# A change to a kernel

A Trainium2 kernel in raw Bass. Each change is traced through the code before it is run; then its result is given, and at the end why.

## The inputs

From the reference program:

~~~python
kernel_name = 'mk_seq_postln_d2_jaxref_r8_a5a202'
~~~

The reference program's inputs, by name, type and shape:

~~~text
L0_attn_x: float32 [1, 2048, 128]
L0_attn_wq: float32 [128, 128]
L0_attn_bq: float32 [128]
L0_attn_wk: float32 [128, 128]
L0_attn_bk: float32 [128]
L0_attn_wv: float32 [128, 128]
L0_attn_bv: float32 [128]
L0_attn_wo: float32 [128, 128]
L0_attn_bo: float32 [128]
L0_ffn_ln_gamma: float32 [128]
L0_ffn_ln_beta: float32 [128]
L0_ffn_router_w: float32 [8, 128]
L0_ffn_gate_up_w: float32 [8, 768, 128]
L0_ffn_down_w: float32 [8, 128, 384]
L0_ffn_shared_gate_up_w: float32 [256, 128]
L0_ffn_shared_down_w: float32 [128, 128]
L1_attn_gamma: float32 [128]
L1_attn_w_qkv: float32 [3072, 128]
L1_attn_w_out: float32 [128, 1024]
L1_ffn_ln1_w: float32 [128]
L1_ffn_ln1_b: float32 [128]
L1_ffn_ln2_w: float32 [128]
L1_ffn_ln2_b: float32 [128]
L1_ffn_conv_w: float32 [128, 1, 3]
L1_ffn_attn_w: float32 [128, 384]
L1_ffn_proj_w: float32 [128, 128]
L1_ffn_router_w: float32 [128, 4]
L1_ffn_expert_wv: float32 [4, 128, 1024]
L1_ffn_expert_proj: float32 [4, 512, 128]
~~~

## The kernel

This version passes the check below. Parts that the changes do not touch are left out, as marked.

~~~python
from contextlib import ExitStack
import concourse.bass as bass
from concourse import mybir
F32 = mybir.dt.float32
BF16 = mybir.dt.bfloat16
I32 = mybir.dt.int32
ALU = mybir.AluOpType
ACT = mybir.ActivationFunctionType
AX = mybir.AxisListType
P = 128
T = 2048
NT = T // P
BLK = 512
NB = T // BLK
TPB = BLK // P
PARTS = ((0, 8), (8, 16))
TABLE_TILES = max(hi - lo for lo, hi in PARTS)
HEADS, HD = 16, 8
NPACK = 4
HPP = HEADS // NPACK
TERMS = 3
PAIRS = HEADS // 2
HALF = 64
K_TERM = (0, 0, 1, 1, 0, 2)
Q_TERM = (0, 1, 0, 1, 2, 0)
PROD = len(K_TERM) * HD
SHIFT0 = PROD
ROWS = PROD + TERMS
LN_EPS = 1e-5
BIG_HEADS, BIG_HD = 8, 128
# ... lines 31 to 35 left out
class Core:
    def __init__(self, nc, stack):
        self.nc, self.used = nc, []
        self.psum = stack.enter_context(nc.psum_tensor("psum", [P, 8, BLK], F32))
    def sb(self, stack, name, shape, dt=F32):
        return stack.enter_context(self.nc.sbuf_tensor(name, shape, dt))
    def sem(self, stack, name):
        self.used.append(self.nc.alloc_semaphore(name))
        return self.used[-1]
# ... lines 45 to 48 left out
def start_counts(eng, *sems):
    for s in sems:
        eng.sem_inc(s, START)
class Chain:
    def __init__(self, eng, sem):
        self.eng, self.sem, self.n = eng, sem, 0
    def link(self, ins):
        self.n += 1
        ins.then_inc(self.sem, 1)
# ... lines 58 to 63 stand in the diff
FINISH = 5
TURN_AFTER = 3
SETS = ((0, 2, 4, 6), (1, 3, 5, 7))
NU = 2 * len(SETS)
EARLY = 2
class Plan:
    def __init__(self, causal, order, beyond):
        self.causal, self.order = causal, order
        self.operands = [("k", 0), ("q", order[0])] + [("k", n) for n in range(1, NB)] + [("q", n) for n in order[1:]]
        self.packs = [(qb, p) for qb in order for p in range(NPACK)]
        self.steps = [(P_, kt) for P_, (qb, p) in enumerate(self.packs) for kt in range(self.key_tiles(qb))]
        self.first = {}
        for s, (pk, kt) in enumerate(self.steps):
# ... lines 77 to 79 left out
        for s in range(len(self.steps)):
            begin.append(begin[-1] + HPP * (0.11 + 0.00085 * (BLK - self.first_col(s))))
# ... lines 82 to 106 left out
        self.last_max = max(u for u, row in enumerate(self.halves) if row)
        self.halves[self.last_max + TURN_AFTER].append(("turn", len(self.packs) - 1))
        self.ring = [("project", s, j) for s in range(2) for j in range(2)]
        for s, mine in enumerate(self.lead):
# ... lines 111 to 116 left out
        for n, item in enumerate(self.ring):
# ... lines 118 to 128 left out
    def bank(self, entry):
        return S_BANK + self.place_of[entry] % S_SLOTS
    def lay(self, ahead):
# ... lines 132 to 138 left out
        lead[2 + NB] += left[:half]
        lead[3 + NB] += left[half:]
# ... lines 141 to 151 left out
    def chunks(self, qb):
        return qb + 1 if self.causal else NB
# ... lines 154 to 180 left out
def small_head_stage(core, tag, src_T, w, bias, cs, arrived, KS, QS, V, place, kbias, OT, causal, order, beyond,
                     tokens, opening, later, front):
    nc, ps = core.nc, core.psum
    scale = float(HD) ** -0.5
    plan = Plan(causal, order, beyond)
    NS, NPK, NOP = len(plan.steps), len(plan.packs), len(plan.operands)
# ... lines 187 to 192 stand in the diff
        sem = lambda n: core.sem(st, f"{tag}_{n}")
        sb = lambda n, s, dt=F32: core.sb(st, f"{tag}_{n}", s, dt)
        t1, t2 = (front.N[:, a:a + 2 * TPB, :].rearrange("p (u t) c -> p u (t c)", u=2) for a in (0, 2 * TPB))
        terms = sb("terms", [P, 2, TERMS, BLK], BF16)
        OD = sb("OD", [P, NPACK, BLK])
        num, den, rden = sb("num", [P, 2, BLK]), sb("den", [P, BLK]), sb("rden", [P, BLK])
        mx = sb("mx", [P, 2, TPB, HPP, NB])
        mxr, mrest = sb("mxr", [P, 2, TPB, HPP]), sb("mrest", [P, TPB, HPP])
        mterm = sb("mterm", [P, 2, TPB, HPP, TERMS], BF16)
        mrow = sb("mrow", [TR, 2, BLK], BF16)
# ... lines 203 to 212 stand in the diff
        sums_in, inverse_ready, inverse_out, inverse_in = (
# ... lines 214 to 221 stand in the diff
        def wait_slot(eng, n):
            item = plan.ring[n]
            if item[0] == "project":
                eng.wait_ge(turned, 2 * item[1] + item[2] + 1)
            elif item[0] == "turn":
                wait_row(eng, item[1])
            else:
                eng.wait_ge(max_done, plan.scores_before[n] + 1)
        def wait_row(eng, pk):
            if pk == 0:
                eng.wait_ge(row_first, 1)
            else:
                eng.wait_ge(row_ready, pk)
        def wait_bank(eng, entry):
# ... lines 236 to 239 left out
            if what == "exp":
                eng.wait_ge(exp_done, of + 1)
            else:
                wait_row(eng, of)
# ... lines 244 to 248 left out
        def wait_shift(eng, pk):
            p, k = pk % NPACK, pk // NPACK
            eng.wait_ge(shift_in[p], 16 * HPP * (k + 1))
        def wait_copies(eng, s, v):
            by_scalar, by_vector = plan.copies(s, v)
# ... lines 254 to 264 stand in the diff
                if tokens:
                    opening.sync(sp)
                    sp.dma_start(tokens[0][:, :, :], tokens[1]).then_inc(tokens_in, 16)
                later(sp)
                def shift(pk):
                    qb, p = plan.packs[pk]
                    wait_row(sp, pk)
                    for j in range(HPP):
                        r = HALF * (j % 2) + SHIFT0
                        sp.dma_start(QS[r:r + TERMS, 2 * p + j // 2, q_cols(qb, 0, BLK)],
                                     mrow[TERMS * j:TERMS * (j + 1), pk % 2, :]).then_inc(shift_in[p], 16)
                def gather(pk):
                    p, k = pk % NPACK, pk // NPACK
                    sp.wait_ge(od_done, pk + 1)
                    if k < NB - 1:
                        if k:
                            sp.wait_ge(finished, k)
                        for j in range(HPP):
# ... lines 283 to 290 stand in the diff
                    if k:
                        sp.wait_ge(inverse_ready, k)
                    sp.dma_start(denc[:, :], sums[k * HEADS:(k + 1) * HEADS, :].rearrange("h (c q) -> (h c) q", c=HD)).then_inc(sums_in, 16)
                def spread_inverse(k):
                    mine = inverse[k * HEADS:(k + 1) * HEADS, :]
                    sp.wait_ge(inverse_ready, k + 1)
                    sp.dma_start(mine.rearrange("h (c q) -> (h c) q", c=HD), rdenc[:, :]).then_inc(inverse_out, 16)
                    sp.wait_ge(inverse_out, 16 * (k + 1))
                    if k:
                        sp.wait_ge(finished, k)
                    for h in range(HEADS):
                        sp.dma_start(rden[h * HD:(h + 1) * HD, :],
                                     mine[h:h + 1, :].broadcast_to([HD, BLK])).then_inc(inverse_in, 16)
                todo = [(plan.due[pk][0], 0, pk) for pk in range(NPK)]
                todo += [(plan.first[pk + 1] + 1.5, 1, pk) for pk in range(NPK)]
                todo += [(plan.first[NPACK * (k + 1)] + 2, 2, k) for k in range(NB - 1)]
                todo += [(plan.first[NPACK * (k + 1)] + FINISH + 0.2, 3, k) for k in range(NB - 1)]
                for _, what, n in sorted(todo):
                    (shift, gather, spread_sums, spread_inverse)[what](n)
# ... lines 310 to 316 stand in the diff
            def _(pool):
# ... lines 318 to 323 stand in the diff
                    pool.tensor_tensor(t1[:, u, :], t1[:, u, :], t2[:, u, :], ALU.add).then_inc(rot, 1)
                def split_rest(s):
                    u = s % 2
                    pool.wait_ge(hi, s + 1)
                    pool.tensor_tensor(t2[:, u, :], t1[:, u, :], terms[:, u, 0, :], ALU.subtract).then_inc(rest, 1)
                def split_low(s):
                    u = s % 2
# ... lines 331 to 337 stand in the diff
                    split_rest(s)
# ... lines 339 to 345 stand in the diff
                    if pk >= 2:
                        wait_row(pool, pk - 2)
                    pool.tensor_copy(mterm[:, u, :, :, 0], mxr[:, u, :, :]).then_inc(split_step, 1)
# ... lines 349 to 356 left out
                    if pk == NPK - 1:
                        for n in front.early:
                            front.power(pool, n)
                    if pk == 2 and tokens:
                        pool.wait_ge(tokens_in, 16)
                        front.add_bias(pool)
                    for k in range(NB - 1):
                        if pk == (NPK - 1 if causal and k == NB - 2 else NPACK * (k + 1) + 1):
                            for p in range(NPACK):
                                pool.wait_ge(gathered[p], 16 * 2 * HPP * (k + 1))
                            pool.wait_ge(inverse_in, 16 * HEADS * (k + 1))
                            pool.tensor_tensor(OT[:, q_cols(order[k], 0, BLK)], num[:, 0, :], rden[:, :], ALU.mult).then_inc(finished, 1)
# ... lines 369 to 372 left out
            def _(pe):
# ... lines 374 to 387 left out
                def values(g):
# ... lines 389 to 392 left out
                    for i in range(TPB):
                        t = g * TPB + i
                        mm = pe.matmul(ps[:, 4 + g, i * P:(i + 1) * P], src_T[:, t * P:(t + 1) * P],
                                       w["wv"][:, :], start=True, stop=True)
                    mm.then_inc(v_ready, 1)
                def place_set(s, v):
# ... lines 399 to 405 left out
                    else:
                        pe.wait_ge(v_done, NB)
                    for t in range(TERMS):
                        for i, u in enumerate(SETS[v]):
                            rows = slice(32 * i, 32 * (i + 1))
                            mm = pe.matmul(ps[:, 4 + i, :], place[rows, which, t, u, :],
                                           terms[rows, s % 2, t, :], start=(t == 0), stop=(t == TERMS - 1))
                            if t == TERMS - 1 and i % 2:
                                mm.then_inc(place_ready, 1)
                def mask(banks, cols, neg, ready, each):
                    for m in range(2):
                        for half in range(2):
                            rows = slice(HALF * half, HALF * (half + 1))
                            mm = pe.matmul(ps[:, banks[half], cols], core.ident2[rows, m, :], neg[rows, m, :],
                                           start=False, stop=(m == 1), skip_group_check=True)
                            if m == 1 and (each or half == 1):
                                mm.then_inc(ready, 1)
                def turn(pk, bank):
# ... lines 424 to 426 left out
                    for qt in range(TPB):
                        mm = pe.matmul(ps[0:TR, bank, qt * P:(qt + 1) * P],
# ... lines 429 to 431 left out
                def max_item(item):
                    if item in plan.place_of:
                        wait_bank(pe, item)
                        turn(item[1], plan.bank(item)).then_inc(s_ready, 1)
# ... lines 436 to 445 left out
                    for half in range(2):
                        rows = slice(HALF * half, HALF * half + PROD)
                        mm = pe.matmul(ps[:, 2 * slot + half, 0:width], QS[rows, 2 * p + i, q_cols(qb, qt * P, P)],
# ... lines 449 to 452 left out
                    else:
                        mm.then_inc(max_ready, 1)
                def score(s, i):
# ... lines 456 to 461 left out
                    for half in range(2):
                        entry = ("exp", e0 + half)
                        wait_bank(pe, entry)
                        rows = slice(HALF * half, HALF * half + ROWS)
                        mm = pe.matmul(ps[:, plan.bank(entry), c:BLK], KS[rows, 2 * p + i, kt * P:(kt + 1) * P],
                                       QS[rows, 2 * p + i, q_cols(qb, c, BLK - c)], start=True, stop=not diagonal,
                                       skip_group_check=True)
                        if not diagonal:
                            mm.then_inc(s_ready, 1)
# ... lines 471 to 473 left out
                def product(s, half):
# ... lines 475 to 477 left out
                    if half == 0:
                        if s == 0:
                            pe.wait_ge(bank_zeroed, 1)
                        if kt == 0 and pk:
                            pe.wait_ge(od_done, pk)
                        pe.wait_ge(exp_done, HPP * (s + 1))
# ... lines 484 to 486 left out
                    for j in range(HPP):
                        e = HPP * s + j
                        mm = pe.matmul(ps[32 * j:32 * j + 2 * HD, AV_BANK, a:b], V[:, kt, HPP * p + j, :],
                                       probs(e, a, b), start=(kt == 0 and half == 0), stop=last,
                                       skip_group_check=True)
                    if half == 1:
                        mm.then_inc(av_done, 1)
                def early(k):
                    if k == front.WHEN["project"][0]:
                        pe.wait_ge(max_done, MAXIMA)
                    for n in front.early:
                        if k == front.WHEN["project"][n]:
                            pe.wait_ge(finished, n + 1)
# ... lines 500 to 536 left out
                        if s >= 1:
                            product(s - 1, half)
                        early(2 * s + half - plan.last_max)
                for half in range(2):
# ... lines 541 to 546 stand in the diff
                    act.wait_ge(rot, s + 1)
                    if s >= 2:
                        act.wait_ge(place_ready, NU * (s - 1))
                    act.activation(terms[:, s % 2, 0, :], t1[:, s % 2, :], ACT.Copy).then_inc(hi, 1)
# ... lines 551 to 560 left out
                def od_copy(pk):
                    p, k = pk % NPACK, pk // NPACK
                    act.wait_ge(av_done, plan.first[pk + 1])
                    if k:
                        act.wait_ge(gathered[p], 16 * 2 * HPP * k)
                    act.activation(OD[:, p, :], ps[:, AV_BANK, :], ACT.Copy).then_inc(od_done, 1)
# ... lines 567 to 578 left out
                def exponential(s, j):
                    c, entry = plan.first_col(s), ("exp", HPP * s + j)
# ... lines 581 to 583 left out
                    act.activation(probs(HPP * s + j, c, BLK), ps[:, plan.bank(entry), c:BLK],
                                   ACT.Exp, scale=scale).then_inc(exp_done, 1)
                def row_copy(pk):
# ... lines 587 to 590 left out
                    act.activation(mrow[:, pk % 2, :], ps[0:TR, plan.bank(entry), :], ACT.Copy).then_inc(row_ready, 1)
                for s in range(NS):
# ... lines 593 to 599 left out
                        for i in range(2):
                            if front.top2 and 2 * s + half - plan.last_max == front.WHEN["exps"][i]:
                                front.exponential(act, 0, i)
# ... lines 603 to 610 stand in the diff
                    which, n = plan.operands[s]
                    if j == 0:
                        dve.wait_ge(*arrived["cs"][n])
# ... lines 614 to 619 left out
                    if bias:
                        dve.scalar_tensor_tensor(out=t[:, s % 2, :], in0=src, scalar=bias[name][:, 0:1],
                                                 in1=by, op0=ALU.add, op1=ALU.mult).then_inc(turned, 1)
                    else:
                        dve.tensor_tensor(t[:, s % 2, :], src, by, ALU.mult).then_inc(turned, 1)
# ... lines 625 to 631 left out
                def values(g):
                    dve.wait_ge(v_ready, g + 1)
                    dst = V[:, g * TPB:(g + 1) * TPB, :, 0:HD]
                    src = ps[:, 4 + g, :].rearrange("p (t h d) -> p t h d", h=HEADS, d=HD)
                    if bias:
                        add = bias["bv"][:, :].rearrange("p (h d) -> p h d", d=HD).unsqueeze(1).broadcast_to([P, TPB, HEADS, HD])
                        dve.tensor_tensor(dst, src, add, ALU.add).then_inc(v_done, 1)
                    else:
                        dve.tensor_copy(dst, src).then_inc(v_done, 1)
# ... lines 641 to 660 left out
                def invert(k):
                    dve.wait_ge(sums_in, 16 * (k + 1))
                    if k:
# ... lines 664 to 682 stand in the diff
                    mine = plan.lead[s]
                    if s + 2 < NOP:
                        turn(s + 2, 0)
# ... lines 686 to 698 left out
                for s in range(NS):
                    for item in plan.halves[2 * s] + plan.halves[2 * s + 1]:
                        max_item(item)
                    for k in range(NB - 1):
                        if s == plan.first[NPACK * (k + 1)] + FINISH:
# ... lines 704 to 706 left out
def routing(dve, act_pair, chain, lg, prob, cand, pick, rank, small, top2):
# ... lines 708 to 712 left out
    def step(ins):
        chain.link(ins)
        chain.settle()
    def first_of(values, top, out):
        step(dve.tensor_tensor(cand[:, :, :], values, wide(top), ALU.is_equal))
        step(dve.tensor_tensor(cand[:, :, :], cand[:, :, :], rank[:, :, :], ALU.mult))
        step(dve.tensor_reduce(v2, cand[:, :, :], AX.X, ALU.max))
        step(dve.tensor_tensor(out, rank[:, :, :], wide(v2), ALU.is_equal))
    step(dve.tensor_reduce(m, lg, AX.X, ALU.max))
# ... lines 722 to 724 left out
    step(dve.tensor_tensor(prob[:, :, :], lg, wide(m), ALU.subtract))
# ... lines 726 to 728 left out
    step(dve.tensor_reduce(r, prob[:, :, :], AX.X, ALU.add))
    step(dve.reciprocal(r, r))
    step(dve.tensor_tensor(prob[:, :, :], prob[:, :, :], wide(r), ALU.mult))
    step(dve.tensor_reduce(m, prob[:, :, :], AX.X, ALU.max))
    yield
    first_of(prob[:, :, :], m, pick[:, 0])
    step(dve.scalar_tensor_tensor(out=prob[:, :, :], in0=pick[:, 0], scalar=-2.0, in1=prob[:, :, :],
                                  op0=ALU.mult, op1=ALU.add))
    step(dve.tensor_reduce(r, prob[:, :, :], AX.X, ALU.max))
    yield
    first_of(prob[:, :, :], r, pick[:, 1])
    step(dve.tensor_tensor(g2, r, m, ALU.subtract))
# ... lines 741 to 777 left out
def dispatch_table(E, K):
# ... lines 779 to 787 left out
    rows = [earlier.reshape(-1), P * np.arange(TABLE_TILES, dtype=f), P * np.arange(TABLE_TILES * K + E - 1, dtype=f)]
# ... lines 789 to 792 left out
class LengthNorm:
    def __init__(self, core, st, tag, X, xnT, gamma):
        self.core, self.X, self.xnT, self.gamma = core, X, xnT, gamma
        sb = lambda n, s: core.sb(st, f"{tag}_{n}", s)
# ... lines 797 to 810 left out
        cols = slice(g * TPB, (g + 1) * TPB)
        pool.wait_ge(self.var_ready, g + 1)
        pool.tensor_tensor(scales[:, :, cols], both[:, :, cols], self.half[:, :, :], ALU.pow).then_inc(self.scale_ready, 1)
    def tensor(self, pe, g):
# ... lines 815 to 817 left out
        for i in range(TPB):
            mm = pe.transpose(self.core.psum[:, NEXT_BANK, i * P:(i + 1) * P], self.N[:, g * TPB + i, :], self.core.ident[:, :])
        mm.then_inc(self.turned, 1)
# ... lines 821 to 829 left out
    def variance(self, dve, chain, g):
        stats, mv, both, scales, shift = self.norm
        cols = slice(g * TPB, (g + 1) * TPB)
# ... lines 833 to 837 left out
        dve.scalar_tensor_tensor(out=both[:, 1, cols], in0=mv[:, cols, 1], scalar=float(P), in1=self.sq[:, cols],
                                 op0=ALU.mult, op1=ALU.mult).then_inc(self.var_ready, 1)
    def length(self, dve, chain, g):
        stats, mv, both, scales, shift = self.norm
        cols = slice(g * TPB, (g + 1) * TPB)
        dve.wait_ge(self.scale_ready, g + 1)
        dve.scalar_tensor_tensor(out=shift[:, cols], in0=mv[:, cols, 0], scalar=-1.0, in1=scales[:, 0, cols],
                                 op0=ALU.mult, op1=ALU.mult).then_inc(self.shifted, 1)
    def normalize(self, dve, chain, g):
        stats, mv, both, scales, shift = self.norm
        cols = slice(g * TPB, (g + 1) * TPB)
# ... lines 849 to 862 left out
class LastNorm:
    def __init__(self, core, st, tag, X, acc, out, order):
        self.core, self.X, self.acc, self.out, self.order = core, X, acc, out, order
        sb = lambda n, s: core.sb(st, f"{tag}_{n}", s)
# ... lines 867 to 873 left out
    def gpsimd(self, pool, g):
        stats, mv, both, scales, shift = self.norm
        cols = slice(g * TPB, (g + 1) * TPB)
        pool.wait_ge(self.var_ready, self.order.index(g) + 1)
# ... lines 878 to 884 left out
        cols = slice(g * TPB, (g + 1) * TPB)
# ... lines 886 to 891 left out
    def normalize(self, dve, chain, g):
        stats, mv, both, scales, shift = self.norm
        dve.wait_ge(self.scale_ready, self.order.index(g) + 1)
# ... lines 895 to 898 left out
    def sync(self, sp):
        rows = self.out.rearrange("(t p) c -> p t c", p=P)
        for n, g in enumerate(self.order):
            cols = slice(g * TPB, (g + 1) * TPB)
            sp.wait_ge(self.done, n + 1)
            sp.dma_start(rows[:, cols, :], self.acc[:, cols, :]).then_inc(self.stored, 16)
        sp.wait_ge(self.stored, 16 * NB)
TURN_BANK, NEXT_BANK = 6, 7
# ... lines 907 to 912 left out
        self.order = [g for mine in self.blocks for g in mine]
# ... lines 914 to 927 left out
class Front:
    LOGITS = ((2, 0), (7, 0))
    COUNT = ((3, 0), (7, 0))
    PLACES = ((0, 0), (7, P))
    def __init__(self, core, st, tag, OT, X, acc, w, w_in, table, top2, xg, blank, order, early, weights, NF, room):
        self.core, self.OT, self.X, self.acc, self.w, self.w_in, self.table = core, OT, X, acc, w, w_in, table
        self.top2, self.xg, self.blank, self.order = top2, xg, blank, order
        E, K = self.E, self.K = table.E, table.K
# ... lines 936 to 953 left out
        sem = lambda n: core.sem(st, f"{tag}_{n}")
        sb = lambda n, s, dt=F32: core.sb(st, f"{tag}_{n}", s, dt)
# ... lines 956 to 971 left out
        self.member_ready, self.cnt_ready, self.cnt_done, self.base_ready, self.pos_ready, self.own_ready = (
            sem(n) for n in ("member_ready", "cnt_ready", "cnt_done", "base_ready", "pos_ready", "own_ready"))
# ... lines 974 to 989 left out
    def add_bias(self, pool):
        pool.wait_ge(*self.w_in)
        for n in range(NB):
            rows = self.X[:, self.block_cols(n), :]
# ... lines 994 to 997 left out
        k, cols = 2 if self.top2 else 1, self.block_cols(n)
# ... lines 999 to 1025 left out
    def project(self, pe, n):
        if n == 0:
            pe.wait_ge(*self.w_in)
        for i, t in enumerate(self.block_tiles(n)):
            mm = pe.matmul(self.core.psum[:, self.P_BANK[n], i * P:(i + 1) * P], self.OT[:, t * P:(t + 1) * P],
                           self.w["wo"][:, :], start=True, stop=True)
        mm.then_inc(self.p_ready, 1)
    def turn(self, pe, n):
# ... lines 1034 to 1036 left out
        for i, t in enumerate(self.block_tiles(n)):
            mm = pe.transpose(self.core.psum[:, self.T_BANK[n], i * P:(i + 1) * P], self.N[:, t, :], self.core.ident[:, :])
        mm.then_inc(self.n_turned, 1)
    def logits(self, pe, n):
        b = self.part_of(n)
        bank, at = self.LOGITS[b]
# ... lines 1043 to 1045 left out
        for t in self.block_tiles(n):
            c = at + (t - self.plan.tiles[b].start) * self.E
            mm = pe.matmul(self.core.psum[:, bank, c:c + self.E], self.hT[:, t * P:(t + 1) * P], self.w["rw"][:, :],
# ... lines 1049 to 1051 left out
    def count(self, pe, b):
        m = len(self.plan.tiles[b]) * self.E
        bank, at = self.COUNT[b]
# ... lines 1055 to 1059 left out
    def chained(self, pe, b):
        m = len(self.plan.tiles[b]) * self.E
        bank, at = self.PLACES[b]
# ... lines 1063 to 1081 left out
        cols = self.part_cols(b)
# ... lines 1083 to 1085 left out
    def step(self, ins):
        self.chain.link(ins)
        self.chain.settle()
    def center(self, dve, n):
        stats, mv, both, scales, shift = self.norm
        cols = self.block_cols(n)
# ... lines 1092 to 1105 left out
        cols = self.block_cols(n)
# ... lines 1107 to 1119 left out
    def routed(self, dve, b):
        E, K, step, plan, table = self.E, self.K, self.step, self.plan, self.table
        cols, n, psum = self.part_cols(b), len(plan.tiles[b]), self.core.psum
        bank, at = self.LOGITS[b]
# ... lines 1124 to 1134 left out
        bank, at = self.COUNT[b]
# ... lines 1136 to 1138 left out
        bank, at = self.PLACES[b]
# ... lines 1140 to 1161 left out
        step(dve.scalar_tensor_tensor(out=until[:, :], in0=count[:, :], scalar=float(P), in1=base[:, :],
                                      op0=ALU.mult, op1=ALU.add))
# ... lines 1164 to 1170 left out
        self.chain.eng = dve
# ... lines 1172 to 1186 left out
def expert_layer(core, tag, front, NF, xg, yg, shared, following, early, closing):
    nc, ps = core.nc, core.psum
    plan, w, acc, hT, X = front.plan, front.w, front.acc, front.hT, front.X
    E, K = plan.E, plan.K
    F, ALL = NF * P, plan.all
    NP = len(PARTS)
    SLOTS, GROUP, AHEAD = 5, 4, len(front.ahead)
    S = NB if shared else 0
    with ExitStack() as st:
        sem = lambda n: core.sem(st, f"{tag}_{n}")
        sb = lambda n, s, dt=F32: core.sb(st, f"{tag}_{n}", s, dt)
        W = sb("W", [P, SLOTS, 3 * F])
# ... lines 1199 to 1213 left out
        with nc.Block() as block:
# ... lines 1215 to 1267 left out
            def _(pe):
# ... lines 1269 to 1275 left out
                def shared_up(u):
                    wait_banks(u)
                    pe.wait_ge(front.h_ready, u + 1)
                    for side in range(2):
                        mm = pe.matmul(ps[:, 2 * side + u % 2, :], shared.sgu[:, side * P:(side + 1) * P],
                                       hT[:, u * BLK:(u + 1) * BLK], start=True, stop=True)
                    mm.then_inc(gu_ready, 1)
                def shared_down(u):
                    wait_down(u)
                    for i in range(TPB):
                        cols = slice(i * P, (i + 1) * P)
                        mm = pe.matmul(ps[:, 4 + u % 2, cols], prod[:, u % 2, cols], shared.sd[:, :], start=True, stop=True)
# ... lines 1288 to 1298 left out
                def up(j):
# ... lines 1300 to 1306 left out
                    for side in range(2):
                        for c in range(NF):
                            a = side * F + c * P
                            mm = pe.matmul(ps[:, 2 * side + n % 2, c * P:(c + 1) * P], weight(j, a, a + P), xT[:, j % 2, :],
                                           start=True, stop=True)
                    mm.then_inc(gu_ready, 1)
                def down(j):
                    n = S + j
                    wait_down(n)
                    for c in range(NF):
                        a = 2 * F + c * P
                        mm = pe.matmul(ps[:, 4 + n % 2, 0:P], prod[:, n % 2, c * P:(c + 1) * P], weight(j, a, a + P),
# ... lines 1319 to 1392 left out
            def _(dve):
# ... lines 1394 to 1396 left out
                def product(n, width):
# ... lines 1398 to 1400 left out
                    dve.tensor_tensor(prod[:, n % 2, 0:width], gate[:, n % 2, 0:width], ps[:, 2 + n % 2, 0:width],
                                      ALU.mult).then_inc(prod_ready, 1)
                def add_shared(u):
                    dve.wait_ge(front.kept, TPB * (u + 1))
                    dve.wait_ge(y_ready, u + 1)
                    rows = acc[:, block_cols(u), :]
                    dve.tensor_tensor(rows, ps[:, 4 + u % 2, :].rearrange("p (t c) -> p t c", c=P), rows, ALU.add).then_inc(y_free, 1)
# ... lines 1408 to 1411 left out
                def collect(q):
# ... lines 1413 to 1418 left out
                    for k in range(K if K > 1 else 0):
                        if k:
                            dve.wait_ge(summed, K * (2 * plan.order.index(q // 2) + q % 2) + k)
                        for t in (2 * q, 2 * q + 1):
                            ins = dve.scalar_tensor_tensor(out=acc[:, t, :], in0=G[:, k, t, :], scalar=front.small[:, 3 + k, t:t + 1],
                                                           in1=acc[:, t, :], op0=ALU.mult, op1=ALU.add)
                        ins.then_inc(summed, 1)
                def settled(g):
                    dve.wait_ge(summed, K * 2 * (plan.order.index(g) + 1))
# ... lines 1428 to 1470 left out
class BlockNorm:
    def __init__(self, core, st, tag, X, hpad, rows, gamma, beta):
        sem = lambda n: core.sem(st, f"{tag}_{n}")
        sb = lambda n, s, dt=F32: core.sb(st, f"{tag}_{n}", s, dt)
        self.core, self.X, self.hpad, self.rows, self.gamma, self.beta = core, X, hpad, rows, gamma, beta
# ... lines 1476 to 1485 left out
    def variance(self, dve, chain, g):
# ... lines 1487 to 1491 left out
        dve.scalar_tensor_tensor(out=both[:, 1, self.cols(g)], in0=one, scalar=LN_EPS, in1=var,
                                 op0=ALU.mult, op1=ALU.add).then_inc(self.var_ready, 1)
# ... lines 1494 to 1498 left out
    def normalize(self, dve, n, g):
        stats, mv, both, scales, shift = self.norm
        dve.wait_ge(self.scale_ready, n + 1)
        if n >= self.rows:
            dve.wait_ge(self.turned, n - self.rows + 1)
# ... lines 1504 to 1509 left out
        dve.scalar_tensor_tensor(out=shift[:, self.cols(g)], in0=mv[:, self.cols(g), 0], scalar=-1.0,
                                 in1=scales[:, 0, self.cols(g)], op0=ALU.mult, op1=ALU.mult).then_inc(self.shifted, 1)
    def transpose(self, pe, n, bank):
        pe.wait_ge(self.n_ready, n + 1)
        for i in range(TPB):
            mm = pe.transpose(self.core.psum[:, bank, i * P:(i + 1) * P], self.N[:, n % self.rows, i, :], self.core.ident[:, :])
        mm.then_inc(self.turned, 1)
# ... lines 1517 to 1533 left out
        self.at, self.before, off, owner = [], [], 0, [None] * self.GROUPS
# ... lines 1535 to 1605 left out
class HeadWeights:
    def __init__(self, core, st, tag, raw, w_in):
        sem = lambda n: core.sem(st, f"{tag}_{n}")
        self.core, self.raw, self.w_in = core, raw, w_in
# ... lines 1610 to 1613 left out
    def tensor(self, pe):
        for n, (left, right) in enumerate((("wq", "wk"), ("wv", "wo"))):
            pe.wait_ge(self.w_in[("qk", "vo")[n]], 32)
            for half in range(2):
                for i in range(TPB):
                    h = TPB * half + i
                    mm = pe.matmul(self.core.psum[:, 2 * n + half, i * P:(i + 1) * P], self.raw[left][:, h, :],
                                   self.raw[right][:, h, :], start=True, stop=True)
                mm.then_inc(self.folded, 1)
# ... lines 1623 to 1630 left out
def big_head_attention(core, tag, xnT, X, raw, hpad, gamma, beta):
    nc, ps = core.nc, core.psum
# ... lines 1633 to 1635 left out
    S_BANKS, G_BANK, O_BANK = 5, 5, 6
    W = P + 1
    with ExitStack() as st:
        sem = lambda n: core.sem(st, f"{tag}_{n}")
        sb = lambda n, s, dt=F32: core.sb(st, f"{tag}_{n}", s, dt)
        ST = sb("ST", [P, plan.GROUPS, TPB, BLK])
        VW = sb("VW", [P, NT, BIG_HEADS, W])
# ... lines 1643 to 1645 left out
        rec = sb("rec", [P, 2, TPB])
        call = sb("call", [P, 3, 8])
        call_set, called = sem("call_set"), sem("called")
# ... lines 1649 to 1655 stand in the diff
        av_done, inverted, added = sem("av_done"), sem("inverted"), sem("added")
        def tile(a, kt):
            c = plan.first_col(a, kt)
# ... lines 1659 to 1661 left out
        with nc.Block() as block:
            @block.gpsimd
            def _(pool):
# ... lines 1665 to 1671 stand in the diff
                    pool.wait_ge(copied, plan.tile0[a] + kt + 1)
                    block_ = tile(a, kt)[:, 0:P]
                    pool.affine_select(out=block_, in_=block_, compare_op=ALU.is_ge, fill=NEG,
# ... lines 1675 to 1681 left out
                for event in plan.events:
                    if event[0] == "score" and event[2] >= TPB * plan.atoms[event[1]][0]:
                        mask(event[1], event[2])
                    elif event[0] == "reduce":
                        reduce(event[1])
                    elif event[0] == "measure":
# ... lines 1688 to 1695 left out
            def _(pe):
# ... lines 1697 to 1712 left out
                def value(t, c):
                    n = 2 * t + c
                    if n >= 2:
                        pe.wait_ge(v_a if n % 2 == 0 else v_d, n // 2)
                    pe.matmul(ps[:, v_bank(n), :], xnT[:, t * P:(t + 1) * P],
                              B[:, TPB * c:TPB * (c + 1), :].rearrange("p h n -> p (h n)"),
                              start=True, stop=True).then_inc(v_ready, 1)
# ... lines 1720 to 1727 left out
                def product(a, kt, half):
                    qb, h = plan.atoms[a]
                    if kt == 0:
# ... lines 1731 to 1737 stand in the diff
                        if kt % TPB == 0:
                            pe.wait_ge(wide_exp, plan.wide0[a] + kt // TPB + 1)
                    else:
                        pe.wait_ge(diag_exp, TPB * a + kt - TPB * qb + 1)
                    for i in plan.columns(a, kt, half):
                        cols = slice((i % 2) * W, (i % 2 + 1) * W)
                        mm = pe.matmul(ps[:, O_BANK + half, cols], ST[:, plan.at[a][kt // TPB], kt % TPB, i * P:(i + 1) * P],
                                       VW[:, kt, h, :], start=(kt == 0 and i % 2 == 0), stop=(kt == TPB * qb + i),
                                       skip_group_check=True)
                    if kt == plan.last(a, half):
                        mm.then_inc(av_done, 1)
                for event in plan.events:
                    if event[0] == "query":
                        query(event[1])
                    elif event[0] == "value":
                        value(event[1], event[2])
                    elif event[0] == "score":
                        score(event[1], event[2])
                    elif event[0] == "product":
                        product(event[1], event[2], event[3])
                    elif event[0] == "fold":
                        fold(event[1])
            @block.scalar
            def _(act):
# ... lines 1762 to 1766 left out
                def value(n):
                    act.wait_ge(v_ready, n + 1)
                    act.activation(VW[:, n // 2, TPB * (n % 2):TPB * (n % 2 + 1), 0:P],
                                   ps[:, v_bank(n), :].rearrange("p (h n) -> p h n", n=P), ACT.Copy).then_inc(v_a, 1)
# ... lines 1771 to 1786 left out
                for event in plan.events:
                    if event[0] == "query":
                        query(event[1])
                    elif event[0] == "value":
                        if event[2] == 0:
                            value(2 * event[1])
                    elif event[0] == "score":
                        score(event[1], event[2])
                    elif event[0] == "subtract":
# ... lines 1796 to 1801 left out
            def _(dve):
                chain = Chain(dve, sem("chain"))
                def value(n):
                    dve.wait_ge(v_ready, n + 1)
                    dve.tensor_copy(VW[:, n // 2, TPB * (n % 2):TPB * (n % 2 + 1), 0:P],
                                    ps[:, v_bank(n), :].rearrange("p (h n) -> p h n", n=P)).then_inc(v_d, 1)
# ... lines 1808 to 1832 left out
                def accumulate(a, half):
# ... lines 1834 to 1839 left out
                    dve.reciprocal(mine.rearrange("p (i o) -> p i o", o=1), sums).then_inc(inverted, 1)
                    dve.wait_ge(inverted, 2 * a + half + 1)
                    for i in range(2):
                        t = TPB * qb + 2 * half + i
                        ins = dve.scalar_tensor_tensor(out=X[:, t, :], in0=ps[:, O_BANK + half, i * W:i * W + P],
# ... lines 1845 to 1863 left out
    nc, ps = core.nc, core.psum
    with ExitStack() as st:
        sem = lambda n: core.sem(st, f"{tag}_{n}")
# ... lines 1867 to 1915 left out
class Opening:
    def __init__(self, core, a, place, kbias, xT, w, bias, cs, stage, columns, zeros):
        sem = lambda n: core.sem(core.stack, n)
        self.core, self.place, self.stage, self.columns, self.zeros = core, place, stage, columns, zeros
# ... lines 1920 to 1923 left out
        self.x_in, self.cs_in = [sem(f"a0_x_in{n}") for n in range(NB)], [sem(f"a0_cs_in{n}") for n in range(NB)]
# ... lines 1925 to 1927 left out
    def sync(self, sp):
# ... lines 1929 to 1934 left out
        sp.dma_start(self.core.ident[:, :], self.a["ident"]).then_inc(self.ident_in, 16)
# ... lines 1936 to 1950 left out
    def gpsimd(self, pool):
        pool.wait_ge(self.ident_in, 16)
        pool.wait_ge(self.blank, 1)
        heads = self.core.ident[:, :].rearrange("p (u j d) -> p u j d", u=PAIRS, j=2)
        for which, terms in enumerate((K_TERM, Q_TERM)):
            for r, t in enumerate(terms):
                for j in range(2):
                    rows = self.place[:, which, t, :, HALF * j + HD * r:HALF * j + HD * (r + 1)]
                    pool.tensor_copy(rows, heads[:, :, j, :]).then_inc(self.made, 1)
    def vector(self, dve):
        dve.memset(self.place[:, :, :, :, :], 0.0).then_inc(self.blank, 1)
    def cast_masks(self, dve):
        core = self.core
        dve.wait_ge(self.ident_in, 16)
        dve.wait_ge(self.masks_in, 48)
        dve.tensor_copy(core.identb[:, :], core.ident[:, :]).then_inc(self.cast, 1)
# ... lines 1967 to 1970 left out
def two_layers(nc, a, out):
    with ExitStack() as stack:
        core = Core(nc, stack)
        core.stack = stack
        sb = lambda n, s, dt=F32: core.sb(stack, n, s, dt)
        core.ident = sb("ident", [P, P])
        core.identb = sb("identb", [P, P], BF16)
        core.ident2, core.neg2, core.neg2t = (sb(n, [P, 2, P], BF16) for n in ("ident2", "neg2", "neg2t"))
        X = sb("X", [P, NT, P])
# ... lines 1980 to 1991 left out
        with ExitStack() as layer:
# ... lines 1993 to 2002 left out
            with ExitStack() as st:
# ... lines 2004 to 2006 left out
                KS = core.sb(st, "a0_KS", [P, PAIRS, T], BF16)
                QS = core.sb(st, "a0_QS", [P, PAIRS, T], BF16)
                V = core.sb(st, "a0_V", [P, NT, HEADS, 2 * HD])
# ... lines 2010 to 2012 left out
                def later(sp):
# ... lines 2014 to 2019 left out
                    for x in xg:
                        rows = x.rearrange("(t p) c -> p t c", p=P)
# ... lines 2022 to 2033 left out
        with ExitStack() as layer:
# ... lines 2035 to 2043 left out
            with ExitStack() as st:
                w = {n: core.sb(st, "a1_" + n, [P, P]) for n in ("wk", "wkr", "wq", "wqr", "wv")}
                KS = core.sb(st, "a1_KS", [P, PAIRS, T], BF16)
                QS = core.sb(st, "a1_QS", [P, PAIRS, T], BF16)
                V = core.sb(st, "a1_V", [P, NT, HEADS, 2 * HD])
# ... lines 2049 to 2086 left out
def layouts(i):
# ... lines 2088 to 2090 left out
    rows = lambda x: np.ascontiguousarray(np.broadcast_to(np.asarray(x).reshape(1, P), (P, P)))
# ... lines 2092 to 2134 left out
~~~

## The check

Each version is built for the chip and then run in the instruction-level simulator with its race detector on. The run must end, and the outputs must be finite and agree with the reference within bounds. A version can fail by a data race, a semaphore race, a deadlock, NaN or inf, wrong values, a read of memory that it has not written, or a refusal by the build. The simulator fills memory that was never written with NaN and refuses most reads of bytes that still belong to an earlier tile.

## Change 1, to the kernel above

~~~diff
--- before.py
+++ after.py
@@ -58,6 +58,7 @@
     def settle(self):
         self.eng.wait_ge(self.sem, self.n)
 S_BANK, S_SLOTS = 4, 3
+SUM_BANK, OUT_BANK = 1, 2
 AV_BANK = 7
 P_SLOTS = 8
 LEAD = 10.0
@@ -187,6 +188,7 @@
     H2 = BLK // 2
     TR = HPP * TERMS
     MAXIMA = len(plan.items)
+    SELF = P - HPP * HD
     def q_cols(qb, a, n):
         return slice(qb * BLK + a, qb * BLK + a + n)
     with ExitStack() as st:
@@ -203,10 +205,11 @@
         denc, rdenc = sb("denc", [P, BLK // HD]), sb("rdenc", [P, BLK // HD])
         sums, inverse = (nc.dram_tensor(f"{tag}_{n}", ((NB - 1) * HEADS, BLK), F32, kind="Internal").ap()
                          for n in ("sums", "inverse"))
-        tokens_in = sem("tokens_in")
+        rows = sb("rows", [P, 2, HPP * HD])
+        tokens_in, selected = sem("tokens_in"), sem("selected")
         turned, rot, hi, rest, mid, low = (sem(n) for n in ("turned", "rot", "hi", "rest", "mid", "low"))
         place_ready, placed_a, placed_d = sem("place_ready"), sem("placed_a"), sem("placed_d")
-        v_ready, v_done, ones_set = sem("v_ready"), sem("v_done"), sem("ones_set")
+        v_ready, v_done, consts_set = sem("v_ready"), sem("v_done"), sem("consts_set")
         bank_zeroed = sem("bank_zeroed")
         max_ready, max_done, mx_ready, row_first, row_ready = (
             sem(n) for n in ("max_ready", "max_done", "mx_ready", "row_first", "row_ready"))
@@ -214,8 +217,7 @@
             sem(n) for n in ("sums_in", "inverse_ready", "inverse_out", "inverse_in"))
         split_step, split_done, shift_in = sem("split_step"), sem("split_done"), [sem(f"shift_in{p}") for p in range(NPACK)]
         s_ready, exp_done, av_done = sem("s_ready"), sem("exp_done"), sem("av_done")
-        od_done, gathered, inverted, finished = (
-            sem("od_done"), [sem(f"gathered{p}") for p in range(NPACK)], sem("inverted"), sem("finished"))
+        od_done, gathered, finished = sem("od_done"), [sem(f"gathered{p}") for p in range(NPACK)], sem("finished")
         def probs(e, lo, hi_):
             k = e % P_SLOTS
             return cs[:, k // NB, (k % NB) * BLK + lo:(k % NB) * BLK + hi_]
@@ -254,11 +256,13 @@
             eng.wait_ge(placed_a, by_scalar)
             if by_vector:
                 eng.wait_ge(placed_d, by_vector)
-        def gather_last(eng, p, heads):
-            for j in heads:
+        def gather_last(eng, p):
+            for j in range(HPP):
                 h, r = (HPP * p + j) * HD, 32 * j + HD
                 eng.dma_start(num[h:h + HD, 1, :], OD[32 * j:32 * j + HD, p, :]).then_inc(gathered[p], 16)
                 eng.dma_start(den[h:h + HD, :], OD[r:r + HD, p, :]).then_inc(gathered[p], 16)
+        def last_gather(p):
+            return 16 * 2 * HPP * (NB if p < NPACK - 1 else NB - 1)
         with nc.Block() as block:
             @block.sync
             def _(sp):
@@ -283,8 +287,8 @@
                             h, r, row = (HPP * p + j) * HD, 32 * j + HD, k * HEADS + HPP * p + j
                             sp.dma_start(num[h:h + HD, 0, :], OD[32 * j:32 * j + HD, p, :]).then_inc(gathered[p], 16)
                             sp.dma_start(sums[row:row + 1, :], OD[r:r + 1, p, :]).then_inc(gathered[p], 16)
-                    else:
-                        gather_last(sp, p, range(HPP if p < NPACK - 1 else HPP // 2))
+                    elif p < NPACK - 1:
+                        gather_last(sp, p)
                 def spread_sums(k):
                     for p in range(NPACK):
                         sp.wait_ge(gathered[p], 16 * 2 * HPP * (k + 1))
@@ -310,7 +314,7 @@
                 front.prefetch(sp)
                 for p in range(NPACK):
                     sp.wait_ge(shift_in[p], 16 * HPP * NB)
-                    sp.wait_ge(gathered[p], 16 * 2 * HPP * NB)
+                    sp.wait_ge(gathered[p], last_gather(p))
                 if tokens:
                     sp.wait_ge(tokens_in, 16)
             @block.gpsimd
@@ -318,6 +322,10 @@
                 if opening:
                     opening.gpsimd(pool)
                 front.begin(pool)
+                heads = core.ident[:, :].rearrange("p (j r) -> p j r", j=HPP)
+                for i in range(2):
+                    pool.tensor_copy(rows[:, i, :].rearrange("p (j d) -> p j d", j=HPP),
+                                     heads[:, :, HD * i:HD * (i + 1)]).then_inc(consts_set, 1)
                 def rotate(s):
                     u = s % 2
                     pool.wait_ge(turned, 2 * (s + 1))
@@ -331,7 +339,7 @@
                     pool.wait_ge(mid, s + 1)
                     pool.tensor_tensor(terms[:, u, 2, :], t2[:, u, :], terms[:, u, 1, :], ALU.subtract).then_inc(low, 1)
                 rotate(0)
-                pool.memset(V[:, :, :, HD:], 1.0).then_inc(ones_set, 1)
+                pool.memset(V[:, :, :, HD:], 1.0).then_inc(consts_set, 1)
                 if opening:
                     pool.memset(opening.zeros[:, :], 0.0).then_inc(opening.zeroed, 1)
                 for s in range(NOP):
@@ -339,7 +347,7 @@
                     if s + 1 < NOP:
                         rotate(s + 1)
                     split_low(s)
-                pool.wait_ge(ones_set, 1)
+                pool.wait_ge(consts_set, 3)
                 for pk in range(NPK):
                     u = pk % 2
                     pool.wait_ge(mx_ready, pk + 1)
@@ -541,6 +549,12 @@
                     product(NS - 1, half)
                 for k in range(2 * NS - plan.last_max, front.WHEN["last"] + 1):
                     early(k)
+                pe.wait_ge(od_done, NPK)
+                pe.wait_ge(front.own_ready, 1)
+                pe.wait_ge(consts_set, 3)
+                for i, bank in enumerate((OUT_BANK, SUM_BANK)):
+                    mm = pe.matmul(ps[SELF:P, bank, :], rows[:, i, :], OD[:, NPACK - 1, :], start=True, stop=True)
+                mm.then_inc(selected, 1)
             @block.scalar
             def _(act):
                 def split_high(s):
@@ -603,8 +617,6 @@
                     if kt == 0 and pk:
                         od_copy(pk - 1)
                 od_copy(NPK - 1)
-                act.wait_ge(od_done, NPK)
-                gather_last(act, NPACK - 1, range(HPP // 2, HPP))
             @block.vector
             def _(dve):
                 def turn(s, j):
@@ -664,19 +676,22 @@
                         dve.wait_ge(inverse_out, 16 * k)
                     dve.reciprocal(rdenc[:, :], denc[:, :]).then_inc(inverse_ready, 1)
                 def finish_last():
-                    for p in range(NPACK):
-                        dve.wait_ge(gathered[p], 16 * 2 * HPP * NB)
+                    cols = q_cols(order[-1], 0, BLK)
+                    for p in range(NPACK - 1):
+                        dve.wait_ge(gathered[p], last_gather(p))
                     dve.wait_ge(finished, NB - 1)
-                    dve.reciprocal(rden[:, :], den[:, :]).then_inc(inverted, 1)
-                    dve.wait_ge(inverted, 1)
-                    dve.tensor_tensor(OT[:, q_cols(order[-1], 0, BLK)], num[:, 1, :], rden[:, :], ALU.mult).then_inc(finished, 1)
+                    front.step(dve.reciprocal(rden[0:SELF, :], den[0:SELF, :]))
+                    dve.tensor_tensor(OT[0:SELF, cols], num[0:SELF, 1, :], rden[0:SELF, :], ALU.mult)
+                    dve.wait_ge(selected, 1)
+                    front.step(dve.reciprocal(rden[SELF:P, :], ps[SELF:P, SUM_BANK, :]))
+                    dve.tensor_tensor(OT[SELF:P, cols], ps[SELF:P, OUT_BANK, :], rden[SELF:P, :], ALU.mult).then_inc(finished, 1)
                 if opening:
                     opening.vector(dve)
                     dve.wait_ge(*arrived["bias"])
                 for s in range(2):
                     for j in range(2):
                         turn(s, j)
-                dve.wait_ge(ones_set, 1)
+                dve.wait_ge(consts_set, 3)
                 for g in range(NB):
                     values(g)
                 for s in range(NOP):
@@ -1649,7 +1664,7 @@
         norm = BlockNorm(core, st, f"{tag}n", X, hpad, 1, gamma, beta)
         early = {g: n for n, g in enumerate(event[1] for event in plan.events if event[0] == "fold")}
         pad_set = sem("pad_set")
-        ones_set, v_ready, v_a, v_d = sem("ones_set"), sem("v_ready"), sem("v_a"), sem("v_d")
+        consts_set, v_ready, v_a, v_d = sem("consts_set"), sem("v_ready"), sem("v_a"), sem("v_d")
         g_ready, g_done, s_ready, copied, masked = (sem(n) for n in ("g_ready", "g_done", "s_ready", "copied", "masked"))
         max_done, row_done = sem("max_done"), sem("row_done")
         wide_sub, wide_exp, diag_sub, diag_exp = (sem(n) for n in ("wide_sub", "wide_exp", "diag_sub", "diag_exp"))
@@ -1665,7 +1680,7 @@
                 pool.memset(call[:, 0, :], 1.0).then_inc(call_set, 1)
                 pool.wait_ge(call_set, 1)
                 pool.partition_all_reduce(call[:, 1, :], call[:, 0, :], P, bass.bass_isa.ReduceOp.max).then_inc(called, 1)
-                pool.memset(VW[:, :, :, P:W], 1.0).then_inc(ones_set, 1)
+                pool.memset(VW[:, :, :, P:W], 1.0).then_inc(consts_set, 1)
                 norm.begin(pool)
                 pool.memset(hpad[:, 0:2], 0.0).then_inc(pad_set, 1)
                 def mask(a, kt):
@@ -1731,7 +1746,7 @@
                         if a == 0 and half == 0:
                             pe.wait_ge(v_a, NT)
                             pe.wait_ge(v_d, NT)
-                            pe.wait_ge(ones_set, 1)
+                            pe.wait_ge(consts_set, 3)
                         elif a:
                             pe.wait_ge(added, 2 * a - 1 + half)
                     if kt < TPB * qb:
~~~

### Trace

1. The diff in order:
   - `SUM_BANK, OUT_BANK = 1, 2` are new PSUM bank names.
   - `SELF = P - HPP * HD` = 128 - 32 = 96.
   - SBUF `rows` [128, 2, 32] F32 is added (256 bytes per partition). Semaphore `selected` is added, `ones_set` becomes `consts_set`, and `inverted` goes.
   - `gather_last` now does all four heads of a pack on SP. `last_gather(p)` is 16·2·4·4 = 512 for p < 3 and 384 for p = 3.
   - SP skips the last gather of pack 3, and its closing wait uses `last_gather(p)`.
   - Pool makes two copies from `core.ident` into `rows`. Its V memset increments `consts_set`, and its wait becomes 3.
   - PE gets three waits and two matmuls into `ps[96:128, 2, :]` and `ps[96:128, 1, :]`.
   - ACT loses its wait on `od_done` and its half of the last gather.
   - DVE gets a new `finish_last`, and its wait before `values` becomes `consts_set` 3.
   - `big_head_attention`: `ones_set` becomes `consts_set`, the VW memset increments it, and the PE wait goes from 1 to 3.

2. `consts_set` in `small_head_stage`. The increments come from `for i in range(2): pool.tensor_copy(...).then_inc(consts_set, 1)`, giving 1 and 2, and from the V memset, giving 3. The waits of Pool, DVE and PE are all for 3, the total. Could Pool's own wait precede an increment? It stands after `rotate(0)`, the memset and the operand loop, so all three producers are already issued. An intermediate value meets no wait. This stage's count is consistent.

3. Operands of the two copies. `heads` views `ident` as [128, 4, 32], so `heads[:, :, 8i:8i+8]` is [128, 4, 8], matching `rows[:, i, :]` viewed as (j d). Is `ident` loaded? In the first layer `opening.gpsimd(pool)` runs first and does `pool.wait_ge(self.ident_in, 16)`. The second layer reuses the same tensor later. The source is SBUF, which Pool may read, and the two copies write disjoint columns.

4. The selection matmul. Column 8j+d of `rows[:, i, :]` is the identity column 32j+8i+d. The output row 96+8j+d is therefore OD row 32j+8i+d: the numerator for i = 0 and the denominator for i = 1. This matches `gather_last`, which takes 32j..32j+8 and then r = 32j+8, with h = (12+j)·8 = 96+8j. The order `(OUT_BANK, SUM_BANK)` agrees with i. K = 128 and M = 32, the output start partition is 96, and N = 512 F32 fills one bank, as the Trainium skill's TensorE and PSUM pages allow. `start=True` overwrites and clears bits only in that bank's fourth quadrant.

5. Could the unused OD rows hold NaN, which times zero would spoil the sum? `od_copy` copies all 128 partitions of AV_BANK, and PE does `pe.wait_ge(bank_zeroed, 1)` before the first product. The zeroing lines are left out, but the semaphore's name and its place agree with a zeroed bank. The rows outside the 16 written per strip would then be finite.

6. Banks 1 and 2 at the end. The new code waits for `od_done` NPK and for `own_ready` 1. `Front.LOGITS` uses bank 2 for its first part, and the early front work also uses banks by way of P_BANK and T_BANK. The lines that increment `own_ready` and set those bank lists are left out, so whether the wait covers every reader of banks 1 and 2 cannot be shown. If DVE raises `own_ready` before `finish_last`, no cycle arises. No fault is visible here.

7. `finish_last` on DVE. `gathered[0..2]` is awaited at 512 and `finished` at NB-1 = 3. For p < 3 each pack posts 8 DMAs per block, 128 counts, times four blocks = 512. Pack 3 posts three blocks = 384, which equals SP's closing wait. `finished` at 3 orders Pool's last read of `rden` before the overwrite. Both reciprocals go through `front.step`, which links and settles the chain before the dependent multiply. The second multiply has one PSUM input and one SBUF input, both starting at partition 96.

8. Does the first multiply, which carries no increment, finish before `finished` reaches 4? VectorE is strict FIFO by the TensorE page, and the later settle waits on a DVE instruction queued behind that multiply. The count on the final multiply therefore follows the earlier write.

9. The waits removed on ACT. `act.wait_ge(od_done, NPK)` protected only ACT's own DMAs. PE now waits `od_done` NPK before its read of OD, and pack 3 has no other last-block reader. Nothing is lost.

10. `big_head_attention`. The semaphore is made fresh by `sem("consts_set")` inside this function, under a different tag from the earlier stages, so their three counts do not land here. The increments printed: `pool.memset(VW[:, :, :, P:W], 1.0).then_inc(consts_set, 1)`, once, outside any loop. The wait printed, in PE's `product` at a = 0, half = 0, kt = 0: `pe.wait_ge(consts_set, 3)`.

11. Could left-out lines add two more? Lines outside the diff are the same as before, when this function had no name `consts_set` and its counter was `ones_set` with a wait for 1. An unchanged line naming it would have failed before the change. The one route left would be a helper that bumps every semaphore in `core.used`, and the printed `start_counts` bumps only those handed to it. So the count stays at 1.

12. Consequence. PE passes `v_a` ≥ 16 and `v_d` ≥ 16, then stops at 3 against 1. No later PE matmul issues, so `av_done` never rises, DVE's `accumulate` lacks its product, and `added` stays put. The function's Block cannot end. The call itself is in left-out lines; `LengthNorm` writes the `xnT` that this function takes, and the constants BIG_HEADS = 8 and BIG_HD = 128 serve it, which points to a live stage.

13. Weighing. The riskiest new accesses in the small-head stage, PSUM banks 1 and 2 behind `own_ready`, show no fault in the printed lines. The wait for 3 on a counter that reaches 1 is met on every schedule. The forecast is that the run will stop with PE waiting for ever in the big-head stage.

Verdict before the run: it deadlocks (chance of passing: 4 in 100).

### Result

The version deadlocked.

~~~text
DeadlockException: Deadlock detected!
simulate(): machine quiescent with 13 timeline(s) still parked — deadlock:
  Core 0: PE is stuck at I-14458 (EventSemaphore, just before kernel.py:1759): b1_consts_set (Sem237) is 1 and must be >= 3. Everything found on this core that adds to it has run; PL I-13665 (Memset, kernel.py:1683) is the last in program order.
  Core 0: ACT is stuck at I-16723 (Activation, kernel.py:1797): b1_wide_sub (Sem248) is 2 and must be >= 3. DVE I-17902 (TensorTensor, kernel.py:1843) would add 1, but comes 4 instructions after I-17896, where DVE is stuck; 45 more instructions would add to it.
  Core 0: PL is stuck at I-137
~~~

## Trying a fix

Steps 10 to 12 found this fault: `b1_consts_set` (Sem237) is the big-head stage's own counter, 1 after the VW memset (PL I-13665), while PE at I-14458 needs 3. The wait must return to 1, the number of its increments; ACT's park at `b1_wide_sub` likely follows, and the Pool line is cut.

~~~diff
--- before.py
+++ after.py
@@ -1747,5 +1747,5 @@
                             pe.wait_ge(v_a, NT)
                             pe.wait_ge(v_d, NT)
-                            pe.wait_ge(consts_set, 3)
+                            pe.wait_ge(consts_set, 1)
                         elif a:
                             pe.wait_ge(added, 2 * a - 1 + half)
~~~

With the wait at 1, the single VW memset satisfies it and PE's products can start, so the chain behind PE is released. The small-head stage keeps its three increments and waits for 3. The patch adds no access or count. The remaining risk is a fault the stop hid: in the stages after the big-head products, or wrong values from the selection matmuls in banks 1 and 2, since outputs were never compared. Chance of passing: 88 in 100.

The patched version passed the check.

The run confirms that a wait for 1 removes the deadlock and that the whole program then ends in the simulator with outputs within the check's bounds; the patched version was not run on a chip. It cures the fault: the VW memset is still ordered before the first product. It gives up nothing of the change, since the rename and the new small-head path stay. The waits for 3 in `small_head_stage` match three increments there and need no mending.

## Why change 1 failed

The rule that decides the case is that a wait may ask for no more than the increments of its own semaphore object add up to. It comes from the code; the Trainium skill's page on debugging hangs also lists unsatisfiable semaphore waits as a cause. Before the change, `ones_set` in this function had one increment and a wait for 1, which protected the order of memset and product. A chip would hang at the wait for 3 too (not run).

The trace in hindsight. The forecast before change 1 was run was right. Steps 10 to 12 decided it and hold. Recounted: `SELF` 96; `last_gather` 512 and 384; three increments in the small-head stage and one in the big-head stage. Step 5 leaned on left-out zeroing lines and the name `bank_zeroed`. Step 6 left open the cover that `own_ready` gives banks 1 and 2, and step 12 inferred that the stage is live. The deadlock settles the last. The patched version keeps the small-head hunks and passes, which settles the first two for the simulator only. No second fault showed.

To carry over. When a rename also raises a wait's count, recount the increments of each semaphore object in every function that the rename reaches; the same name in another function may be a different counter with its own producers, as it is here.
